# A change to a kernel

A Trainium2 kernel in Tile. Each change is traced through the code before it is run; then its result is given, and at the end why.

## The inputs

From the reference program:

~~~python
kernel_name = 'mk_adaln_d1_jaxref_r4_04c994'
~~~

The reference program's inputs, by name, type and shape:

~~~text
L0_attn_hidden_states: float32 [4, 512, 512]
L0_attn_Wq: float32 [512, 384]
L0_attn_Wk: float32 [512, 384]
L0_attn_Wv: float32 [512, 768]
L0_attn_Wa: float32 [512, 6]
L0_attn_Wb: float32 [512, 6]
L0_attn_Wg: float32 [512, 768]
L0_attn_Wo: float32 [768, 512]
L0_attn_conv_wq: float32 [384, 4]
L0_attn_conv_wk: float32 [384, 4]
L0_attn_conv_wv: float32 [768, 4]
L0_attn_A_log: float32 [6]
L0_attn_dt_bias: float32 [6]
L0_attn_norm_weight: float32 [128]
L0_ffn_w_gate: float32 [2048, 512]
L0_ffn_w_up: float32 [2048, 512]
L0_ffn_w_down: float32 [512, 2048]
L0_c: float32 [4, 512]
L0_wmod: float32 [512, 3072]
~~~

## The kernel

This version passes the check below. Lines that stand in the diff are not repeated here, as marked.

~~~python
from contextlib import ExitStack
import concourse.bass as bass
import concourse.tile as tile
from concourse import mybir
from concourse.masks import make_identity
from concourse._compat import with_exitstack
F32 = mybir.dt.float32
AF = mybir.ActivationFunctionType
ALU = mybir.AluOpType
AX = mybir.AxisListType
PSUM = bass.MemoryType.PSUM
DRAM = bass.MemoryType.DRAM
P = 128
B, T, D = 4, 512, 512
H, DK, DV = 6, 64, 128
FF = 2048
NT = T // P
C = 64
NC = T // C
S = 32
# ... lines 21 to 26 stand in the diff
FAR = -30000.0
NEVER = -3.0e38
@with_exitstack
def adaln_block(
    ctx: ExitStack,
    tc: tile.TileContext,
    x: bass.AP,
    w_q: bass.AP,
    w_k: bass.AP,
    w_v: bass.AP,
    w_ab: bass.AP,
    w_g: bass.AP,
    w_o: bass.AP,
    conv_q: bass.AP,
    conv_k: bass.AP,
    conv_v: bass.AP,
    a_log: bass.AP,
    dt_bias: bass.AP,
    norm_weight: bass.AP,
    w_gate_t: bass.AP,
    w_up_t: bass.AP,
    w_down_t: bass.AP,
    c_t: bass.AP,
    w_mod: bass.AP,
    out: bass.AP,
):
    nc = tc.nc
# ... lines 54 to 60 stand in the diff
    ident = const.tile([P, P], F32, name="ident")
    make_identity(nc, ident)
    eps = const.tile([P, 1], F32, name="eps")
# ... lines 64 to 77 stand in the diff
    pool.memset(blk[C:P, C:P], 1.0)
    upto = wpool.tile([P, P], F32, name="upto")
    pool.affine_select(
        out=upto, in_=blk, pattern=[[1, P]], compare_op=ALU.is_ge, fill=0.0, base=0,
        channel_multiplier=-1,
    )
    start = wpool.tile([P, NC, C + 1], F32, name="start")
    pool.memset(start, NEVER)
    for par in range(2):
        v = start[par * C : (par + 1) * C, par::2, 1:]
        pool.memset(v, 0.0)
        pool.affine_select(
# ... lines 90 to 96 stand in the diff
                t[lo : lo + C, :, 1, :], ident[lo : lo + C, None, lo : lo + C].broadcast_to([C, NT, C])
            )
    kpad = stat.tile([P, 2, NC, C], F32, name="kpad")
    pool.memset(kpad, 0.0)
    qpad = stat.tile([P, 2, NC + 1, C], F32, name="qpad")
    pool.memset(qpad, 0.0)
    for u in range(2):
        us = slice(u * C, (u + 1) * C)
        pool.tensor_copy(qpad[us, u, NC, :], ident[us, us])
    inv_t = [stat.tile([P, NC, 2, C], F32, name=f"inv_t{i}") for i in range(2)]
    for t in inv_t:
        pool.memset(t, 0.0)
    t11 = stat.tile([P, NC, 2, S], F32, name="t11")
    t22 = stat.tile([P, NC, 2, S], F32, name="t22")
    pool.memset(t11, 0.0)
    pool.memset(t22, 0.0)
    xs_ = stat.tile([P, NC, 2, C], F32, name="xs_")
    pool.memset(xs_, 0.0)
    for par in range(2):
        r0 = par * C + S
        pool.tensor_copy(
            xs_[r0 : r0 + S, :, par, S:], ident[r0 : r0 + S, None, r0 : r0 + S].broadcast_to([S, NC, S])
        )
    sc8 = [stat.tile([P, H, NC], F32, name=f"sc8_{i}") for i in range(2)]
    y8 = [stat.tile([P, H, NC], F32, name=f"y8_{i}") for i in range(2)]
    for i in range(2):
        pool.memset(sc8[i], 1.0)
        pool.memset(y8[i], 0.0)
    gd = [dr.tile([H, NC, C + 1], F32, name=f"gd{i}", bufs=1) for i in range(2)]
    yd = [dr.tile([H, NC, C], F32, name=f"yd{i}", bufs=1) for i in range(2)]
    far = stat.tile([H, NC, 1], F32, name="far")
    pool.memset(far, FAR)
    for t in gd:
# ... lines 130 to 136 stand in the diff
            pt = pm[:, : KD * B].rearrange("p (t b) -> p t b", b=B)
            for t in range(KD):
                for k in range(KD):
                    pe.matmul(
                        pt[:, t, :], wm[:, k, t * P : (t + 1) * P], sc_t[:, k, :],
                        start=(k == 0), stop=(k == KD - 1),
                    )
            vec.tensor_scalar_add(mod_t[:, MOD[j]], pt, 1.0 if j in (1, 4) else 0.0)
            return
        for k in range(KD):
            pe.matmul(pm[:B, :], sc_t[:, k, :], wm[:, k, :], start=(k == 0), stop=(k == KD - 1))
        val = w2.tile([P, D], F32, tag="acc", bufs=3, name=f"val{j}")[:B]
        vec.tensor_copy(val, pm[:B, :])
        mag = w2.tile([P, D], F32, tag="tmp", bufs=2, name=f"mag{j}")[:B]
        vec.scalar_tensor_tensor(mag, val, -1.0, val, ALU.mult, ALU.max)
        vec.tensor_scalar(val, val, 0.0, 2.0, ALU.is_ge, ALU.mult)
        vec.tensor_scalar_add(val, val, -1.0)
        vec.scalar_tensor_tensor(mag, mag, 0.25, val, ALU.max, ALU.mult)
        sp.dma_start(gate_d[j // 3], mag)
    modulation(1)
    modulation(0)
    def load(pool_, src, n, name, **kw):
        t = pool_.tile([P, KD, n], F32, name=name, **kw)
        sp.dma_start(t, src.rearrange("(k p) f -> p k f", p=P))
        return t
# ... lines 162 to 174 stand in the diff
        sp.dma_start(cw[nm], src.rearrange("(n p) i -> p n i", p=P))
    neg_a = wpool.tile([P, H], F32, name="neg_a")
    sp.dma_start(neg_a, a_log.partition_broadcast(P))
    act.activation(neg_a, neg_a, AF.Exp)
    pool.tensor_scalar(neg_a, neg_a, -1.0, None, ALU.mult)
    dtb = wpool.tile([P, H], F32, name="dtb")
# ... lines 181 to 219 stand in the diff
                pe.matmul(
                    pv[:, c, :], ht[:, k, c * P : (c + 1) * P], wab[:, k, :],
                    start=(k == 0), stop=(k == KD - 1),
                )
        def small(nm):
            return w2.tile([P, H, NT], F32, tag=nm, bufs=1, name=f"{nm}{b}")
        z, e, t, t2, s, beta = (small(n) for n in ("z", "e", "t", "t2", "s", "beta"))
        gy = w2.tile([P, 2, H, NT], F32, tag="gy", bufs=1, name=f"gy{b}")
        g, y = gy[:, 0], gy[:, 1]
        vec.tensor_tensor(
            z, pv[:, :, 0:H].rearrange("p c h -> p h c"),
            dtb[:, :, None].broadcast_to([P, H, NT]), ALU.add,
        )
        act.activation(beta, pv[:, :, H : 2 * H].rearrange("p c h -> p h c"), AF.Exp, scale=-1.0)
        vec.tensor_scalar_add(beta, beta, 1.0)
        vec.reciprocal(beta, beta)
        vec.scalar_tensor_tensor(e, z, -1.0, z, ALU.mult, ALU.max)
        act.activation(e, e, AF.Exp, scale=-1.0)
        vec.tensor_scalar_add(t, e, 2.0)
        vec.reciprocal(t, t)
        vec.tensor_mul(t, t, e)
        vec.tensor_mul(t2, t, t)
        vec.tensor_scalar_mul(s, t2, 1.0 / 17.0)
        for n in (15.0, 13.0, 11.0, 9.0, 7.0, 5.0, 3.0):
            vec.scalar_tensor_tensor(s, s, 1.0 / n, t2, ALU.add, ALU.mult)
        vec.scalar_tensor_tensor(s, s, 1.0, t, ALU.add, ALU.mult)
        vec.tensor_scalar_max(z, z, 0.0)
        vec.scalar_tensor_tensor(s, s, 2.0, z, ALU.mult, ALU.add)
        vec.tensor_tensor(g, s, neg_a[:, :, None].broadcast_to([P, H, NT]), ALU.mult)
# ... lines 249 to 255 stand in the diff
            for par in range(2):
                r = slice(par * C, (par + 1) * C)
                pool.tensor_scalar(dst[r, :, par::2], src[r], f, None, ALU.mult)
        pgt = ps.tile([P, 512], F32, tag="tr", bufs=1, name=f"pgt{b}")
        pe.transpose(pgt[: 2 * n, :P], gyf, ident)
        gyt = w2.tile([2 * n, P], F32, tag="gyt", bufs=1, name=f"gyt{b}")
        act.copy(gyt, pgt[: 2 * n, :P])
        sp.dma_start(
            gd[b % 2].rearrange("h (c a) i -> (h c) a i", a=2)[:, :, 1:],
            gyt[:n].rearrange("p (a i) -> p a i", a=2),
        )
        sp.dma_start(yd[b % 2].rearrange("h (c a) i -> (h c) (a i)", a=2), gyt[n:])
    def conv_silu(w, col, taps, tcol, ht, nm):
        pp = ps.tile([P, T], F32, tag="mm", name=f"pp_{nm}")
        for k in range(KD):
            pe.matmul(
                pp, w[:, k, col * P : (col + 1) * P], ht[:, k, :], start=(k == 0), stop=(k == KD - 1)
            )
        acc = w2.tile([P, T], F32, tag="acc", bufs=3, name=f"acc_{nm}")
        act.activation(acc, pp, AF.Copy, scale=taps[:, tcol, TAPS - 1 : TAPS])
        for i in range(1, TAPS):
            vec.scalar_tensor_tensor(
                acc[:, i:], pp[:, : T - i], taps[:, tcol, TAPS - 1 - i : TAPS - i], acc[:, i:],
                ALU.mult, ALU.add,
            )
        act.activation(acc, acc, AF.Silu)
        return acc
# ... lines 283 to 289 stand in the diff
        return sq
    ex, at = {}, {}
# ... lines 292 to 302 stand in the diff
                ef, ef, start.rearrange("p c i -> p (c i)"), FAR, ALU.add, ALU.max
            )
            act.activation(ef, ef, AF.Exp)
            pool.tensor_tensor(
                e[:, :, 1:], e[:, :, 1:], sc8[b % 2][:, h, :, None].broadcast_to([P, NC, C]), ALU.mult
            )
            ex[b, h] = e
        yield
        r = unit_norm(kt, 1.0, f"k{n}")
        kf = k_[:, :, 0::2, :]
        vec.tensor_mul(
            kf, kt.rearrange("p (c a i) -> p c a i", a=2, i=C), r.rearrange("p (c a i) -> p c a i", a=2, i=C)
        )
        for u in range(2):
# ... lines 317 to 328 stand in the diff
                    start=True, stop=True,
                )
            vec.tensor_tensor(
                a[:, u * NT : (u + 1) * NT].rearrange("p g a i -> p (g a) i"),
                pa.rearrange("p c (a i) -> p (c a) i", a=2), ex[b, 2 * p + u][:, :, 1:], ALU.mult,
            )
        half = H * NT * 4 // NP
        for r in range(4):
            rows = slice(r * S, (r + 1) * S)
            sp.dma_start(
                ad[b][p * half : (p + 1) * half].rearrange("(g r) j i -> r j g i", r=4)[r],
                a[rows, :, r // 2, (r % 2) * S : (r % 2 + 1) * S],
            )
# ... lines 342 to 350 stand in the diff
        yield
        for j in range(1, S - 1):
            m = S - 1 - j
            v = tmp[:, : m * j].rearrange("p (i c) -> p i c", c=j)
            vec.tensor_tensor(
                v, pm[:, j, j + 1 :, None].broadcast_to([n, m, j]),
                t[:, j : j + 1, :j].broadcast_to([n, m, j]), ALU.mult,
            )
            vec.tensor_add(t[:, j + 1 :, :j], t[:, j + 1 :, :j], v)
            if j % 5 == 0:
                yield
        vec.tensor_copy(pm, t.rearrange("p i c -> p c i"))
        td[b] = dr.tile([n, S, S], F32, tag="td", name=f"td{b}")
        ttd[b] = dr.tile([n, S, S], F32, tag="ttd", name=f"ttd{b}")
        sp.dma_start(td[b], t)
# ... lines 366 to 390 stand in the diff
            h = 2 * p + u
            for par in range(2):
                sp.dma_start(
# ... lines 394 to 400 stand in the diff
            us = slice(u * C, (u + 1) * C)
            eng = vec if u == 0 else pool
            eng.tensor_mul(
                qpad[us, u, :NC, :], qt[us].rearrange("p (c i) -> p c i", i=C),
                r[us].rearrange("p (c i) -> p c i", i=C),
            )
        yield
        vts = []
        for u in range(2):
            vts.append(conv_silu(wv, u, cw["v"], 2 * p + u, ht, f"v{n}_{u}"))
            yield
        rs = []
        for half in range(2):
            rt = w2.tile([P, 2, 2, 2, DV], F32, tag="r", bufs=3, name=f"r{n}_{half}")
            pvt = ps.tile([P, 2, 2, P], F32, tag="tr", bufs=1, name=f"pvt{n}_{half}")
            for u in range(2):
                for c in range(2):
                    cs = slice((2 * half + c) * P, (2 * half + c + 1) * P)
                    pe.transpose(pvt[:, u, c, :], vts[u][:, cs], ident)
            for par in range(2):
                rows = slice(par * C, (par + 1) * C)
                act.activation(
                    rt[rows, :, par].rearrange("p c u v -> p u c v"), pvt[rows], AF.Copy, scale=-1.0
                )
            if half == 0:
                pool.memset(rt[C:P, 0, 0], 0.0)
            rs.append(rt)
        yield
        ls, yk = {}, {}
        for u in range(2):
# ... lines 431 to 442 stand in the diff
                    l[:, :, 1:3, :], pcr[:, :, :, 0, :],
                    e[:, cs, 1:].rearrange("p (c a) i -> p c a i", a=2), ALU.mult,
                )
                vec.tensor_tensor(
                    l[:, :, 0:4:3, :], pcr[:, :, :, 1, :],
                    e[:, cs, C : C + 1].rearrange("p (c a) i -> p c a i", a=2).broadcast_to([P, 2, 2, C]),
                    ALU.mult,
                )
                y = w2.tile([P, 4, C], F32, tag="yk", bufs=4, name=f"yk{n}_{u}_{half}")
                vec.tensor_tensor(
                    y, pc[:, :, 1, :], y8[b % 2][:, h, cs, None].broadcast_to([P, 4, C]), ALU.mult
                )
                ls[u, half], yk[u, half] = l, y
            yield
        sg = w2.tile([P, 2, T], F32, tag="sg", bufs=1, name=f"sg{n}")
        for u in range(2):
            pg = ps.tile([P, T], F32, tag="mm", name=f"pg{n}_{u}")
            for k in range(KD):
                pe.matmul(
                    pg, wg[:, k, u * DV : (u + 1) * DV], ht[:, k, :], start=(k == 0), stop=(k == KD - 1)
                )
            act.activation(sg[:, u, :], pg, AF.Silu)
            yield
        it = inv_t[(NP * b + p) % 2]
        third = H * NT * 4 // NP
        tb, ttb = (
            t[b][p * third : (p + 1) * third].rearrange("(g r) i c -> r i g c", r=4) for t in (td, ttd)
        )
        for par in range(2):
            r0 = par * C
# ... lines 473 to 490 stand in the diff
                    pw[:, c], yk[u, half][:, 2 * i : 2 * i + 2, :], it[:, u * NT + c],
                    start=True, stop=True,
                )
            gs = slice(u * NT, (u + 1) * NT)
            vec.tensor_copy(it[C:P, gs, 0, :], pw[0:C, :, 0, :])
            act.copy(it[0:C, gs, 1, :], pw[C:P, :, 1, :])
        yield
        return dict(b=b, p=p, r=rs, l=ls, it=it, sg=sg)
    def scan(st, ot):
        b, p = st["b"], st["p"]
        n = f"{b}_{p}"
        rs, it = st["r"], st["it"]
        for half in range(2):
            o = w2.tile([P, 2, 2, DV], F32, tag="o", bufs=2, name=f"o{n}_{half}")
            for i in range(4):
                c = 4 * half + i
                t, par = divmod(i, 2)
# ... lines 508 to 518 stand in the diff
                        start=True, stop=True,
                    )
                if c < NC - 1:
                    nh, ni = divmod(c + 1, 4)
# ... lines 523 to 529 stand in the diff
            vec.tensor_reduce(ms, osq, AX.X, ALU.add)
            act.activation(ms, ms, AF.Sqrt, scale=1.0 / DV, bias=eps)
            vec.reciprocal(ms, ms)
            pool.tensor_tensor(of, of, ms[:, :, None].broadcast_to([P, 4, DV]), ALU.mult)
            pot = ps.tile([P, 2, 2, P], F32, tag="tr", bufs=1, name=f"pot{n}_{half}")
            for u in range(2):
                for t in range(2):
                    pe.transpose(pot[:, u, t, :], o[:, t, u, :], ident)
            hs = slice(half * 2 * P, (half + 1) * 2 * P)
            vec.scalar_tensor_tensor(
                ot[:, 2 * p : 2 * p + 2, hs], pot.rearrange("p u t v -> p u (t v)"), nw,
                st["sg"][:, :, hs], ALU.mult, ALU.mult,
# ... lines 542 to 662 stand in the diff
    import concourse.bacc as bacc
    from concourse.bass_utils import run_bass_kernel_spmd
    a = {k: np.asarray(v) for k, v in inputs.items()}
    laid_out = [
        ("x", a[_PRE + "hidden_states"]),
        ("w_q", a[_PRE + "Wq"]),
        ("w_k", a[_PRE + "Wk"]),
        ("w_v", a[_PRE + "Wv"]),
        ("w_ab", np.concatenate([a[_PRE + "Wa"], a[_PRE + "Wb"]], axis=1)),
        ("w_g", a[_PRE + "Wg"]),
        ("w_o", a[_PRE + "Wo"]),
        ("conv_q", a[_PRE + "conv_wq"]),
        ("conv_k", a[_PRE + "conv_wk"]),
        ("conv_v", a[_PRE + "conv_wv"]),
        ("a_log", a[_PRE + "A_log"]),
        ("dt_bias", a[_PRE + "dt_bias"]),
        ("norm_weight", a[_PRE + "norm_weight"]),
        ("w_gate_t", a["L0_ffn_w_gate"].T),
        ("w_up_t", a["L0_ffn_w_up"].T),
        ("w_down_t", a["L0_ffn_w_down"].T),
        ("c_t", a["L0_c"].T),
        ("w_mod", a["L0_wmod"]),
    ]
    nc = bacc.Bacc("TRN2", target_bir_lowering=False, num_devices=1)
    arrays, args = {}, []
    for name, v in laid_out:
        v = np.ascontiguousarray(v)
        arrays[f"in_{name}_dram"] = v
        args.append(
            nc.dram_tensor(f"in_{name}_dram", v.shape, mybir.dt.from_np(v.dtype), kind="ExternalInput").ap()
        )
    out = nc.dram_tensor("out_dram", (B, T, D), F32, kind="ExternalOutput").ap()
    with tile.TileContext(nc) as tc:
        adaln_block(tc, *args, out)
    r = run_bass_kernel_spmd(nc, [arrays], core_ids=[0])
    return r.results[0]["out_dram"]
~~~

## The check

Each version is built for the chip and then run in the instruction-level simulator with its race detector on. The run must end, and the outputs must be finite and agree with the reference within bounds. A version can fail by a data race, a semaphore race, a deadlock, NaN or inf, wrong values, a read of memory that it has not written, or a refusal by the build. The simulator fills memory that was never written with NaN and refuses most reads of bytes that still belong to an earlier tile. Tile gives a tile its slot at its first write; tiles of one tag take their slots in the order in which the code first writes them, while other ready work may be reordered; a deadlock over slots is found when the kernel is built.

## Change 1, to the kernel above

~~~diff
--- before.py
+++ after.py
@@ -21,6 +21,7 @@
 KD = D // P
 NP = H // 2
 NF = FF // P
+NQ = 4
 TAPS = 4
 EPS = 1e-5
 G_FLOOR = -1000.0
@@ -54,7 +55,6 @@
     vec, act, pool, pe, sp = nc.vector, nc.scalar, nc.gpsimd, nc.tensor, nc.sync
     const = ctx.enter_context(tc.tile_pool(name="const", bufs=1))
     dram = ctx.enter_context(tc.tile_pool(name="dram", bufs=1, space=DRAM))
-    xmid = [dram.tile([T, D], F32, name=f"xmid{b}") for b in range(B)]
     gate_d = dram.tile([2, B, D], F32, name="gate_d")
     sc_t = const.tile([P, KD, B], F32, name="sc_t")
     sp.dma_start(sc_t, c_t.rearrange("(k p) b -> p k b", p=P))
@@ -64,14 +64,13 @@
     pool.memset(eps, EPS)
     mod_t = const.tile([P, 4, KD, B], F32, name="mod_t")
     MOD = {0: 0, 1: 1, 3: 2, 4: 3}
-    attn = ExitStack()
-    wpool = attn.enter_context(tc.tile_pool(name="wpool", bufs=1))
-    stat = attn.enter_context(tc.tile_pool(name="stat", bufs=1))
-    big = attn.enter_context(tc.tile_pool(name="big", bufs=2))
-    w1 = attn.enter_context(tc.tile_pool(name="w1", bufs=1))
-    w2 = attn.enter_context(tc.tile_pool(name="w2", bufs=2))
-    dr = attn.enter_context(tc.tile_pool(name="dr", bufs=2, space=DRAM))
-    ps = attn.enter_context(tc.tile_pool(name="ps", bufs=2, space=PSUM))
+    wpool = ctx.enter_context(tc.tile_pool(name="wpool", bufs=1))
+    stat = ctx.enter_context(tc.tile_pool(name="stat", bufs=1))
+    w1 = ctx.enter_context(tc.tile_pool(name="w1", bufs=1))
+    w2 = ctx.enter_context(tc.tile_pool(name="w2", bufs=2))
+    fp = ctx.enter_context(tc.tile_pool(name="fp", bufs=2))
+    dr = ctx.enter_context(tc.tile_pool(name="dr", bufs=2, space=DRAM))
+    ps = ctx.enter_context(tc.tile_pool(name="ps", bufs=2, space=PSUM))
     blk = wpool.tile([P, P], F32, name="blk")
     pool.memset(blk, 0.0)
     pool.memset(blk[0:C, 0:C], 1.0)
@@ -90,7 +89,7 @@
             out=v, in_=v, pattern=[[0, NC // 2], [1, C]], compare_op=ALU.is_equal, fill=NEVER,
             base=0, channel_multiplier=-1,
         )
-    ki = [stat.tile([P, NT, 3, C], F32, name=f"ki{i}") for i in range(4)]
+    ki = [stat.tile([P, NT, 3, C], F32, name=f"ki{i}") for i in range(NP)]
     for t in ki:
         for lo in (0, C):
             pool.tensor_copy(
@@ -130,7 +129,7 @@
         sp.dma_start(t[:, :, 0:1], far)
     act.activation(sc_t, sc_t, AF.Silu)
     def modulation(j):
-        wm = big.tile([P, KD, D], F32, tag="big", name=f"wm{j}")
+        wm = w1.tile([P, KD, D], F32, tag="ht0" if j == 0 else "ht1", name=f"wm{j}")
         sp.dma_start(wm, w_mod[:, j * D : (j + 1) * D].rearrange("(k p) f -> p k f", p=P))
         pm = ps.tile([P, 512], F32, tag="mm", name=f"pm{j}")
         if j in MOD:
@@ -162,13 +161,12 @@
     def load_x(b):
         ts = []
         for c in range(NT):
-            t = w2.tile([P, D], F32, tag="xt", bufs=4, name=f"xt{b}_{c}")
+            t = w2.tile([P, D], F32, tag="xn", bufs=4, name=f"xt{b}_{c}")
             sp.dma_start(t, x[b, c * P : (c + 1) * P, :])
             ts.append(t)
         return ts
     x0 = load_x(0)
     wab = load(wpool, w_ab, 2 * H, "wab")
-    wk = load(wpool, w_k, H * DK, "wk")
     cw = {}
     for nm, src, n in (("q", conv_q, NP), ("k", conv_k, NP), ("v", conv_v, H)):
         cw[nm] = wpool.tile([P, n, TAPS], F32, name=f"conv_{nm}")
@@ -181,39 +179,40 @@
     sp.dma_start(dtb, dt_bias.partition_broadcast(P))
     nw = wpool.tile([P, 1], F32, name="nw")
     sp.dma_start(nw, norm_weight.rearrange("(p o) -> p o", o=1))
-    wq = load(wpool, w_q, H * DK, "wq")
-    wo = wpool.tile([P, H, D], F32, name="wo")
-    sp.dma_start(wo, w_o.rearrange("(h p) f -> p h f", p=P))
-    def gate_rows(wp, which, b):
-        g = wp.tile([P, D], F32, tag="gate", bufs=1, name=f"gate{which}_{b}")
+    def gate_rows(which, b):
+        g = w1.tile([P, D], F32, tag=f"gate{which}", name=f"gate{which}_{b}")
         sp.dma_start(g, gate_d[which, b].partition_broadcast(P))
         return g
-    def normed_t(pp, wp, hp, b, which, xts, inplace):
-        ht = hp.tile([P, KD, T], F32, tag="big", name=f"ht{which}_{b}")
+    def normed_t(b, which, xts):
+        ht = w1.tile([P, KD, T], F32, tag=f"ht{which}", name=f"ht{which}_{b}")
+        xns = []
         for c in range(NT):
             xt = xts[c]
-            st = wp.tile([P, vec.BN_STATS_DIM], F32, tag="st", name=f"st{which}_{b}_{c}")
+            st = w2.tile([P, vec.BN_STATS_DIM], F32, tag="st", name=f"st{which}_{b}_{c}")
             vec.bn_stats(st, xt)
-            mv = wp.tile([P, vec.BN_AGGR_DIM], F32, tag="mv", name=f"mv{which}_{b}_{c}")
+            mv = w2.tile([P, vec.BN_AGGR_DIM], F32, tag="mv", name=f"mv{which}_{b}_{c}")
             vec.bn_aggr(mv, st)
-            rstd = wp.tile([P, 1], F32, tag="rstd", name=f"rstd{which}_{b}_{c}")
+            rstd = w2.tile([P, 1], F32, tag="rstd", name=f"rstd{which}_{b}_{c}")
             act.activation(rstd, mv[:, 1:2], AF.Sqrt, bias=eps)
             vec.reciprocal(rstd, rstd)
-            xn = xt if inplace else wp.tile([P, D], F32, tag="xn", name=f"xn{which}_{b}_{c}")
+            xn = xt
+            if which == 1:
+                xn = w2.tile([P, D], F32, tag="xn", bufs=4, name=f"xn{b}_{c}")
             vec.tensor_scalar(xn, xt, mv[:, 0:1], rstd, ALU.subtract, ALU.mult)
-            pt = pp.tile([P, KD, P], F32, tag="tr", bufs=1, name=f"pxt{which}_{b}_{c}")
-            for k in range(KD):
-                pe.transpose(pt[:, k, :], xn[:, k * P : (k + 1) * P], ident)
-            for k in range(KD):
-                act.activation(
-                    ht[:, k, c * P : (c + 1) * P], pt[:, k, :], AF.Identity,
-                    bias=mod_t[:, 2 * which, k, b : b + 1],
-                    scale=mod_t[:, 2 * which + 1, k, b : b + 1],
-                )
+            xns.append(xn)
+            yield
+        for k in range(KD):
+            pt = ps.tile([P, NT, P], F32, tag="tr", bufs=1, name=f"pxt{which}_{b}_{k}")
+            for c in range(NT):
+                pe.transpose(pt[:, c, :], xns[c][:, k * P : (k + 1) * P], ident)
+            act.activation(
+                ht[:, k, :], pt.rearrange("p c i -> p (c i)"), AF.Identity,
+                bias=mod_t[:, 2 * which, k, b : b + 1], scale=mod_t[:, 2 * which + 1, k, b : b + 1],
+            )
             yield
         return ht
     def head_scalars(b, ht):
-        pab = ps.tile([P, 512], F32, tag="prep", name=f"pab{b}")
+        pab = ps.tile([P, 512], F32, tag="mm", name=f"pab{b}")
         pv = pab[:, : NT * 2 * H].rearrange("p (c h) -> p c h", h=2 * H)
         for c in range(NT):
             for k in range(KD):
@@ -249,7 +248,7 @@
         vec.tensor_scalar_max(g, g, G_FLOOR)
         n = H * NT
         gyf = gy.rearrange("p a h c -> p (a h c)")
-        pd = ps.tile([P, 512], F32, tag="prep", name=f"pd{b}")
+        pd = ps.tile([P, 512], F32, tag="mm", name=f"pd{b}")
         pe.matmul(pd[:, :n], upto, gyf[:, :n], start=True, stop=True)
         act.activation(gyf[:, n:], pd[:, :n], AF.Exp)
         for dst, src, f in ((sc8[b % 2], beta, -1.0), (y8[b % 2], y, 1.0)):
@@ -283,7 +282,7 @@
     def unit_norm(t, scale, nm):
         sq = w2.tile([P, T], F32, tag="sq", bufs=1, name=f"sq_{nm}")
         pool.tensor_mul(sq, t, t)
-        pn = ps.tile([P, T], F32, tag="prep", name=f"pn_{nm}")
+        pn = ps.tile([P, T], F32, tag="mm", name=f"pn_{nm}")
         pe.matmul(pn, blk, sq, start=True, stop=True)
         act.activation(sq, pn, AF.Sqrt, scale=scale)
         vec.reciprocal(sq, sq)
@@ -292,11 +291,12 @@
     ad, td, ttd = {}, {}, {}
     def keys(b, p, ht):
         n = f"{b}_{p}"
-        k_ = ki[(NP * b + p) % 4]
-        kt = conv_silu(wk, p, cw["k"], p, ht, f"k{n}")
+        k_ = ki[p]
+        wk = load(w2, w_k[:, p * P : (p + 1) * P], P, f"wk{n}", tag="wkq")
+        kt = conv_silu(wk, 0, cw["k"], p, ht, f"k{n}")
         for u in range(2):
             h = 2 * p + u
-            e = w2.tile([P, NC, C + 1], F32, tag="ex", bufs=7, name=f"ex{b}_{h}")
+            e = w2.tile([P, NC, C + 1], F32, tag="ex", bufs=H, name=f"ex{b}_{h}")
             ef = e.rearrange("p c i -> p (c i)")
             sp.dma_start(ef, gd[b % 2][h].rearrange("c i -> (c i)").partition_broadcast(P))
             vec.tensor_tensor_scan(
@@ -317,12 +317,12 @@
             us = slice(u * C, (u + 1) * C)
             pool.tensor_copy(kpad[us, u].rearrange("p (c a) i -> p c a i", a=2), kf[us])
         yield
-        a = w2.tile([P, NC, 2, C], F32, tag="at", bufs=4, name=f"at{n}")
+        a = w2.tile([P, NC, 2, C], F32, tag="at", bufs=NP, name=f"at{n}")
         at[b, p] = a
         if p == 0:
             ad[b] = dr.tile([H * NT * 4, S, S], F32, tag="ad", name=f"ad{b}")
         for u in range(2):
-            pa = ps.tile([P, NT, P], F32, tag="prep", name=f"pa{n}_{u}")
+            pa = ps.tile([P, NT, P], F32, tag="mm", name=f"pa{n}_{u}")
             for c in range(NT):
                 pe.matmul(
                     pa[:, c, :], kpad[:, u, 2 * c : 2 * c + 2, :], k_[:, c, 0::2, :],
@@ -342,9 +342,9 @@
         yield
     def inverses(b):
         n = H * NT * 4
-        pm = w1.tile([n, S, S], F32, tag="pm", name=f"pm_{b}")
+        pm = w2.tile([P, S, S], F32, tag="r", bufs=3, name=f"pm_{b}")[:n]
         sp.dma_start(pm, ad[b])
-        t = w1.tile([n, S, S], F32, tag="ti", name=f"ti_{b}")
+        t = w2.tile([P, S, S], F32, tag="r", bufs=3, name=f"ti_{b}")[:n]
         tmp = w1.tile([n, S * S // 4], F32, tag="tip", name=f"tip_{b}")
         vec.tensor_copy(t, pm.rearrange("p j i -> p i j"))
         vec.memset(t.rearrange("p i j -> p (i j)")[:, :: S + 1], 1.0)
@@ -366,25 +366,17 @@
         sp.dma_start(ttd[b], pm)
         yield
     hts = {}
-    def ahead(b, part):
-        if part == 0:
-            xts = x0 if b == 0 else load_x(b)
-            hts[b] = yield from normed_t(ps, w2, big, b, 0, xts, True)
-            head_scalars(b, hts[b])
-            if b == 0:
-                for j in (2, 3, 4, 5):
-                    modulation(j)
-            yield
-            yield from keys(b, 0, hts[b])
-        elif part == 1:
-            yield from keys(b, 1, hts[b])
-            yield from keys(b, 2, hts[b])
-        else:
-            yield from inverses(b)
+    def first_part(b):
+        hts[b] = yield from normed_t(b, 0, x0 if b == 0 else load_x(b))
+        head_scalars(b, hts[b])
+        yield
+        for p in range(NP):
+            yield from keys(b, p, hts[b])
     def prepare(b, p):
         n = f"{b}_{p}"
         ht = hts[b]
-        k_ = ki[(NP * b + p) % 4]
+        k_ = ki[p]
+        wq = load(w2, w_q[:, p * P : (p + 1) * P], P, f"wq{n}", tag="wkq")
         wv = load(w2, w_v[:, p * 2 * DV : (p + 1) * 2 * DV], 2 * DV, f"wv{n}", tag="wvg", bufs=3)
         wg = load(w2, w_g[:, p * 2 * DV : (p + 1) * 2 * DV], 2 * DV, f"wg{n}", tag="wvg", bufs=3)
         for u in range(2):
@@ -394,7 +386,7 @@
                     ex[b, h][(1 - par) * C : (2 - par) * C, par::2, 1:],
                     yd[b % 2][h, par::2, :].partition_broadcast(C),
                 )
-        qt = conv_silu(wq, p, cw["q"], p, ht, f"q{n}")
+        qt = conv_silu(wq, 0, cw["q"], p, ht, f"q{n}")
         yield
         r = unit_norm(qt, float(DK), f"q{n}")
         for u in range(2):
@@ -431,12 +423,12 @@
             h = 2 * p + u
             e = ex[b, h]
             for half in range(2):
-                pc = ps.tile([P, 4, 2, C], F32, tag="prep", name=f"pc{n}_{u}_{half}")
+                pc = ps.tile([P, 4, 2, C], F32, tag="mm", name=f"pc{n}_{u}_{half}")
                 for i in range(4):
                     c = 4 * half + i
                     lhs = k_[:, c // 2, c % 2 : c % 2 + 2, :]
                     pe.matmul(pc[:, i], lhs, qpad[:, u, c : NC + 1 : NC - c, :], start=True, stop=True)
-                l = w2.tile([P, 2, 4, C], F32, tag="l", bufs=6, name=f"l{n}_{u}_{half}")
+                l = w2.tile([P, 2, 4, C], F32, tag="l", bufs=5, name=f"l{n}_{u}_{half}")
                 cs = slice(4 * half, 4 * half + 4)
                 pcr = pc.rearrange("p (c a) s i -> p c a s i", a=2)
                 vec.tensor_tensor(
@@ -473,18 +465,18 @@
             sp.dma_start(t11[r0 : r0 + S, :, par, :], tb[2 * par])
             sp.dma_start(t22[r0 + S : r0 + C, :, par, :], ttb[2 * par + 1])
             sp.dma_start(it[r0 : r0 + S, :, par, :S], ttb[2 * par])
-        px = ps.tile([P, NC, 2, S], F32, tag="prep", name=f"px{n}")
+        px = ps.tile([P, NC, 2, S], F32, tag="mm", name=f"px{n}")
         for g in range(NC):
             pe.matmul(px[:, g], at[b, p][:, g], t11[:, g], start=True, stop=True)
         act.copy(xs_[:, :, :, :S], px)
         yield
-        pxt = ps.tile([P, NC, 2, S], F32, tag="prep", name=f"pxt{n}")
+        pxt = ps.tile([P, NC, 2, S], F32, tag="mm", name=f"pxt{n}")
         for g in range(NC):
             pe.matmul(pxt[:, g], xs_[:, g], t22[:, g], start=True, stop=True)
         act.copy(it[:, :, :, S:], pxt)
         yield
         for u in range(2):
-            pw = ps.tile([P, NT, 2, C], F32, tag="prep", name=f"pw{n}_{u}")
+            pw = ps.tile([P, NT, 2, C], F32, tag="mm", name=f"pw{n}_{u}")
             for c in range(NT):
                 half, i = divmod(c, 2)
                 pe.matmul(
@@ -508,11 +500,11 @@
                 tok = slice(par * C, (par + 1) * C)
                 cha = slice((1 - par) * C, (2 - par) * C)
                 r = rs[half][:, t, par]
-                pf = ps.tile([P, 2, DV], F32, tag="seq", bufs=3, name=f"pf{n}_{c}")
+                pf = ps.tile([P, 2, DV], F32, tag="seq", bufs=2, name=f"pf{n}_{c}")
                 for u in range(2):
                     pe.matmul(pf[:, u], it[:, u * NT + c // 2], r[:, u], start=True, stop=True)
                 act.copy(r[tok], pf[tok])
-                pm = ps.tile([P, 2, DV], F32, tag="seq", bufs=3, name=f"pm{n}_{c}")
+                pm = ps.tile([P, 2, DV], F32, tag="seq", bufs=2, name=f"pm{n}_{c}")
                 for u in range(2):
                     pe.matmul(
                         pm[:, u], st["l"][u, half][:, t, 2 * par : 2 * par + 2, :], r[:, u],
@@ -523,7 +515,7 @@
                     vec.tensor_copy(rs[nh][tok, ni // 2, ni % 2], pm[tok])
                 act.copy(o[tok, t], pm[cha])
                 yield
-            osq = w2.tile([P, 4, DV], F32, tag="osq", bufs=1, name=f"osq{n}_{half}")
+            osq = w2.tile([P, 4, DV], F32, tag="sq", bufs=1, name=f"osq{n}_{half}")
             of = o.rearrange("p t u v -> p (t u) v")
             pool.tensor_mul(osq, of, of)
             ms = w2.tile([P, 4], F32, tag="ms", name=f"ms{n}_{half}")
@@ -542,121 +534,123 @@
             )
             yield
     def project(b, ot):
-        ga = gate_rows(w2, 0, b)
+        ga = gate_rows(0, b)
+        wos = []
+        for p in range(NP):
+            t = w2.tile([P, 2, D], F32, tag="wvg", bufs=3, name=f"wo{b}_{p}")
+            sp.dma_start(t, w_o[p * 2 * DV : (p + 1) * 2 * DV, :].rearrange("(h p) f -> p h f", p=P))
+            wos.append(t)
+        mids[b] = []
         for c in range(NT):
-            xr = w2.tile([P, D], F32, tag="xt", bufs=4, name=f"xr{b}_{c}")
-            sp.dma_start(xr, x[b, c * P : (c + 1) * P, :])
+            xm = fp.tile([P, D], F32, tag="xm", bufs=4, name=f"xm{b}_{c}")
+            sp.dma_start(xm, x[b, c * P : (c + 1) * P, :])
             pw = ps.tile([P, D], F32, tag="mm", name=f"pwo{b}_{c}")
             for h in range(H):
                 pe.matmul(
-                    pw, ot[:, h, c * P : (c + 1) * P], wo[:, h, :], start=(h == 0), stop=(h == H - 1)
+                    pw, ot[:, h, c * P : (c + 1) * P], wos[h // 2][:, h % 2, :],
+                    start=(h == 0), stop=(h == H - 1),
                 )
             tmp = w2.tile([P, D], F32, tag="tmp", bufs=2, name=f"tmpa{b}_{c}")
             vec.tensor_mul(tmp, pw, ga)
-            pool.tensor_add(tmp, tmp, xr)
-            sp.dma_start(xmid[b][c * P : (c + 1) * P, :], tmp)
-            yield
+            pool.tensor_add(xm, xm, tmp)
+            mids[b].append(xm)
+            yield
+    def feed_forward(b):
+        xm = mids[b]
+        ht = yield from normed_t(b, 1, xm)
+        gb = gate_rows(1, b)
+        hids, wdn = {}, {}
+        def down(q):
+            for c in range(NT):
+                pd = ps.tile([P, D], F32, tag="ffn", bufs=3, name=f"pd{b}_{q}_{c}")
+                for i in range(NQ):
+                    pe.matmul(
+                        pd, hids[q, i][:, c * P : (c + 1) * P], wdn[q, i // 2][:, i % 2, :],
+                        start=(i == 0), stop=(i == NQ - 1),
+                    )
+                tmp = w2.tile([P, D], F32, tag="tmp", bufs=2, name=f"tmpf{b}_{q}_{c}")
+                vec.tensor_mul(tmp, pd, gb)
+                pool.tensor_add(xm[c], xm[c], tmp)
+                if q == NF // NQ - 1:
+                    sp.dma_start(out[b, c * P : (c + 1) * P, :], xm[c])
+                yield
+        for i in range(NF):
+            q, j = divmod(i, NQ)
+            cs = slice(i * P, (i + 1) * P)
+            w = fp.tile([P, 2, KD, P], F32, tag="fw", bufs=3, name=f"wgu{b}_{i}")
+            for a, src in enumerate((w_gate_t, w_up_t)):
+                sp.dma_start(w[:, a], src[:, cs].rearrange("(k p) f -> p k f", p=P))
+            if j % 2 == 1:
+                wd = fp.tile([P, 2, D], F32, tag="fwd", bufs=2, name=f"wdn{b}_{i}")
+                sp.dma_start(
+                    wd, w_down_t[(i - 1) * P : (i + 1) * P, :].rearrange("(j p) d -> p j d", p=P)
+                )
+                wdn[q, j // 2] = wd
+            pgu = []
+            for a in range(2):
+                pj = ps.tile([P, T], F32, tag="ffn", bufs=3, name=f"pgu{b}_{i}_{a}")
+                for k in range(KD):
+                    pe.matmul(pj, w[:, a, k, :], ht[:, k, :], start=(k == 0), stop=(k == KD - 1))
+                pgu.append(pj)
+            hid = fp.tile([P, T], F32, tag="hid", bufs=6, name=f"hid{b}_{i}")
+            act.activation(hid, pgu[0], AF.Silu)
+            vec.tensor_mul(hid, hid, pgu[1])
+            hids[q, j] = hid
+            yield
+            if j == 0 and q > 0:
+                yield from down(q - 1)
+        yield from down(NF // NQ - 1)
+    mids = {}
+    def stepped(gens):
+        got = [None] * len(gens)
+        left = dict(enumerate(gens))
+        while left:
+            for i, gen in list(left.items()):
+                try:
+                    next(gen)
+                except StopIteration as e:
+                    got[i] = e.value
+                    del left[i]
+                    continue
+                yield
+        return got
     def together(gens, steps):
-        got = [None] * len(gens)
         left = dict(enumerate(gens))
         while left:
             for i, gen in list(left.items()):
                 try:
                     for _ in range(steps[i]):
                         next(gen)
-                except StopIteration as e:
-                    got[i] = e.value
+                except StopIteration:
                     del left[i]
-        return got
     outs = {}
     def second_half(st):
         b, p = st["b"], st["p"]
         if p == 0:
             outs[b] = w1.tile([P, H, T], F32, tag="ot", name=f"ot{b}")
         yield from scan(st, outs[b])
-        if p == NP - 1:
-            yield from project(b, outs[b])
-    def chain(*gens):
-        for g in gens:
-            yield from g
-    together([chain(*(ahead(0, i) for i in range(3)))], (1,))
-    ready = together([prepare(0, 0)], (1,))[0]
-    for i in range(B * NP):
-        b, p = divmod(i, NP)
-        gens, steps = [second_half(ready)], [1]
-        if i + 1 < B * NP:
-            gens.append(prepare(*divmod(i + 1, NP)))
-            steps.append(1)
-        if b + 1 < B:
-            gens.append(ahead(b + 1, p))
-            steps.append(1)
-        if p == NP - 1:
-            together(gens[2:], (1,))
-            gens, steps = gens[:2], steps[:2]
-        got = together(gens, steps)
-        ready = got[1] if len(got) > 1 else None
-    attn.close()
-    def load_ffn(pool_, i):
-        cs = slice(i * P, (i + 1) * P)
-        tiles = []
-        for nm, src in (("wgt", w_gate_t), ("wup", w_up_t)):
-            t = pool_.tile([P, KD, P], F32, name=f"{nm}{i}")
-            sp.dma_start(t, src[:, cs].rearrange("(k p) f -> p k f", p=P))
-            tiles.append(t)
-        t = pool_.tile([P, D], F32, name=f"wdn{i}")
-        sp.dma_start(t, w_down_t[cs, :])
-        return [*tiles, t]
-    with ExitStack() as ffn:
-        fw = ffn.enter_context(tc.tile_pool(name="fw", bufs=1))
-        fh = ffn.enter_context(tc.tile_pool(name="fh", bufs=2))
-        f2 = ffn.enter_context(tc.tile_pool(name="f2", bufs=2))
-        pf_ = ffn.enter_context(tc.tile_pool(name="pf", bufs=3, space=PSUM))
-        def load_mid(b):
-            ts = []
-            for c in range(NT):
-                t = f2.tile([P, D], F32, tag="xt", bufs=8, name=f"xm{b}_{c}")
-                sp.dma_start(t, xmid[b][c * P : (c + 1) * P, :])
-                ts.append(t)
-            return ts
-        xm = load_mid(0)
-        weights = [load_ffn(fw, i) for i in range(NF)]
-        for b in range(B):
-            if b > 0:
-                xm = load_mid(b)
-            ht = together([normed_t(pf_, f2, fh, b, 1, xm, False)], (1,))[0]
-            gb = gate_rows(f2, 1, b)
-            acc = [
-                pf_.tile([P, D], F32, tag=f"acc{c}", bufs=1, name=f"pacc{b}_{c}") for c in range(NT)
-            ]
-            def down(i, hid):
-                for c in range(NT):
-                    pe.matmul(
-                        acc[c], hid[:, c * P : (c + 1) * P], weights[i][2],
-                        start=(i == 0), stop=(i == NF - 1),
-                    )
-            last = None
-            for i in range(NF):
-                pgu = []
-                for j in range(2):
-                    pj = pf_.tile([P, T], F32, tag="mm", name=f"pgu{b}_{i}_{j}")
-                    for k in range(KD):
-                        pe.matmul(
-                            pj, weights[i][j][:, k, :], ht[:, k, :],
-                            start=(k == 0), stop=(k == KD - 1),
-                        )
-                    pgu.append(pj)
-                if last is not None:
-                    down(i - 1, last)
-                hid = f2.tile([P, T], F32, tag="hid", bufs=3, name=f"hid{b}_{i}")
-                act.activation(hid, pgu[0], AF.Silu)
-                vec.tensor_mul(hid, hid, pgu[1])
-                last = hid
-            down(NF - 1, last)
-            for c in range(NT):
-                y = f2.tile([P, D], F32, tag="y", bufs=3, name=f"y{b}_{c}")
-                vec.tensor_mul(y, acc[c], gb)
-                pool.tensor_add(y, y, xm[c])
-                sp.dma_start(out[b, c * P : (c + 1) * P, :], y)
+    def attention(b):
+        yield from first_part(b)
+        ready = yield from stepped([inverses(b), prepare(b, 0)])
+        if b == 0:
+            for j in (2, 3, 4, 5):
+                modulation(j)
+        for p in range(NP):
+            gens = [second_half(ready[-1])]
+            if p + 1 < NP:
+                gens.append(prepare(b, p + 1))
+            ready = yield from stepped(gens)
+    for b in range(B + 1):
+        gens, steps = [], []
+        if b < B:
+            gens.append(attention(b))
+            steps.append(5)
+        if b > 0:
+            gens.append(feed_forward(b - 1))
+            steps.append(2)
+        together(gens, steps)
+        if b < B:
+            together([project(b, outs[b])], (1,))
 _PRE = "L0_attn_"
 def kernel(**inputs):
     import numpy as np
~~~

### Trace

1. The diff, in order.
   - `NQ = 4` is added. `xmid` goes. The pools `big`, `fw`, `fh`, `f2`, `pf` are replaced by w1, w2, `fp` and one `ps`, all open to the end.
   - `ki` has 3 tiles. `wm` uses tags ht0/ht1. x tiles use tag xn, 4 slots. wk/wq are loaded per pair (tag wkq), wo per pair (tag wvg).
   - `normed_t` transposes by k, with [P, NT, P] tiles in tr. PSUM tag prep becomes mm, seq has 2 slots, ffn has 3.
   - ex has 6 slots, at 3, l 5. pm/ti move into tag r; osq moves into tag sq.
   - `project` keeps its result in xm. `feed_forward` runs in quarters of four hidden blocks. `stepped`, `attention` and a new driver order the work.

2. PSUM banks: mm 2, tr 1, seq 2, ffn 3 make 8, of 8. pxt, pgu and pd are each 512 fp32, one bank. `pf` [P, 2, DV] takes one padded bank.

3. SBUF bytes per partition, with 32-byte padding.
   - const: 512+32+256+64 = 864.
   - wpool: 512+512+2080+192+64+64+96+32+32+32 = 3616.
   - stat: ki 9216, kpad 4096, qpad 4608, inv_t 8192, t11/t22 4096, xs_ 4096, sc8/y8 768, far 32 = 35104.
   - w1: ht 16384, gates 4096, tip 1024, ot 12288 = 33792.
   - w2: xn 8192, st/mv/rstd 192, acc 6144, tmp 4096, six smalls 576, gy 192, gyt 512, sq 2048, wkq 4096, ex 12480, at 12288, r 12288, wvg 12288, l 10240, yk 4096, sg 4096, o 4096, ms 64 = 97984.
   - fp: xm 8192, fw 12288, fwd 8192, hid 12288 = 40960.
   - The total is 212320. The Trainium skill (SBUF) gives 224 KiB less 16 KiB of scratch, about 208 KiB = 212992. The sum leaves about 500 bytes: thin, but it fits. The passing attention phase adds up to 211328 by the same count.

4. Does `prepare(b, 0)` look up `td[b]` before `inverses(b)` sets it? `inverses` yields once after the memset, then at j = 5, 10, 15, 20, 25, 30, so `td[b]` is set on its 8th step. `prepare` yields after qt, qpad, v0, v1, r, two ls steps and two sg steps, so it reaches `for t in (td, ttd)` on its 10th. `inverses` also goes first in each round. The key exists, and the DRAM tile is already written in trace order.

5. Tag r, 3 slots: pm, ti, r_0 fill them; r_1 (round 5) must wait for pm or ti, whose last reads are traced in round 8. Is there a cycle? `inverses` uses only the DMA from `ad[b]`, VectorE work, tip and DMAs into td/ttd. It takes nothing from tr, mm or later r tiles, so it finishes while r_1 and `pvt` in tr wait. Sizes agree: 2·2·2·128 = 32·32 = 1024 words. `[:n]` gives 96 rows, and the DMA from `ad[b]` writes all of them.

6. Tag l, 5 slots, pair p scanned while p+1 is prepared. The old tiles hold 4; the new (0,0) takes the fifth. The new (0,1) and (1,0) take what scan half 0 frees. The new (1,1), traced in round 7, needs an old half-1 tile, last read at c = 7 in round 9. Its `pc` holds an mm bank meanwhile. Chunks 5 to 7 need seq, rs, `it` and o, none of them behind mm. Two seq banks suffice: pf(c) frees at `act.copy(r[tok], pf[tok])`, pm(c) at its copies. The wait resolves. It resembles the sg wait already there: sg(p+1) in round 8 waits for the read of sg(p) in round 10.

7. With sg pending, pg_0 and pg_1 hold both mm banks, and px now queues behind them. The release is the multiply reading `pot` half 1. It needs tr (free after pvt) and osq in tag sq. The order of sq is unit_norm's tile (round 2), osq_0 (round 5), osq_1 (round 10); the first ends with the qpad products, which need no mm bank held by pg. No cycle forms.

8. Tag xn between `attention(b)` and `feed_forward(b-1)`. Turn 1: attention takes 5 steps, loading xt0..3, normalising four and transposing k = 0. Then feed_forward asks for xn_0 and xn_1, which wait until xt tiles are last read at k = 3 in turn 2. Those transposes precede any pxt1 in tr, and st/mv/rstd for xt were traced earlier. Nothing in attention waits on the feed-forward tiles there.

9. `normed_t` arithmetic: `pt[:, c, :]` takes token block c of features k; flattened it is T columns with features on partitions, so `mod_t[:, 2*which+1, k, b]` is the right [P, 1] scale. For which = 1, indices 2 and 3 come from modulation 3 and 4, traced inside `attention(0)`, before `feed_forward(0)`. gate_d[0] and gate_d[1], from j = 2 and 5, are also written before `project(0)`.

10. Weights. wk slice p has 128 columns, so `conv_silu(wk, 0, cw["k"], p, ...)` selects the former column block with the same taps. `wos[h // 2][:, h % 2, :]` holds rows h·128 onward. ki[p] is overwritten only by keys(b+1, p), traced after prepare(b, p). ex needs 6 and at needs 3 per batch; the next batch starts after the last reads.

11. Feed-forward. wd at i = 1 covers rows 0..255 as wdn[0, 0]; i = 3 gives wdn[0, 1]. At i = 4 hid(1,0) is the fifth of 6, then down(0) reads four hids; the next wd is written at i = 5. The last quarter is q = 3 from the closing call, and only it stores. `start=(i == 0)`, `stop=(i == NQ - 1)` form a closed group in each pd tile. Adding gated quarters to xm equals the old sum up to fp32 rounding. Is xm altered before normalisation reads it? All four reads stand before any `pool.tensor_add(xm[c], ...)`. That add takes SBUF operands only, legal for GpSimd; PSUM is read by VectorE and ScalarE.

12. Carry-over. xm(b) is written by project(b) after feed_forward(b-1) is drained by `together`. ot(b) is read by project(b) before second_half of b+1 writes ot. `mids = {}` runs before any call. `ready[-1]` is prepare's dict for each p used; at p = 2 no further scan uses it.

13. Weighing: no printed line gives an unwritten read or an unordered access. The riskiest new accesses are the fifth l slot and r_1 behind `inverses`, closed by the scan's seq-only needs and by `inverses` needing only its own tiles. The next risk is space, with about 500 bytes left. The forecast is a pass, with a build refusal or a slot deadlock as the remaining doubts.

Verdict before the run: it passes the check (chance of passing: 80 in 100).

### Result

The version passed the check. It also gave the right result on a Trainium2 chip.

## Why change 1 passed

A near version deadlocked:

~~~text
DeadlockException: Deadlock detected!
Tile wm2_332 (needed by I-333, InstDMACopy from kernel.py::133) is waiting for a slot of tag 'ht0' of pool 'w1' (bufs=1); all of that tag's slots are held by ht0_0_215.
Tile wm5_387 (needed by I-388, InstDMACopy from kernel.py::133) is waiting for a slot of tag 'ht1' of pool 'w1' (bufs=1); all of that tag's slots are held by wm3_347.
Tile wk0_2_501 (needed by I-502, InstDMACopy from kernel.py::159) is waiting for a slot of tag 'wkq' of pool 'w2' (bufs=2); all of that tag's slots are held by wk0_0_402, wk0_1_452.
[cut]
~~~

From that version to this one (the hunks that bear on the fault; 3 others are left out):

~~~diff
--- before.py
+++ after.py
@@ -130,5 +130,5 @@
     act.activation(sc_t, sc_t, AF.Silu)
     def modulation(j):
-        wm = w1.tile([P, KD, D], F32, tag=f"ht{j % 2}", name=f"wm{j}")
+        wm = w1.tile([P, KD, D], F32, tag="ht0" if j == 0 else "ht1", name=f"wm{j}")
         sp.dma_start(wm, w_mod[:, j * D : (j + 1) * D].rearrange("(k p) f -> p k f", p=P))
         pm = ps.tile([P, 512], F32, tag="mm", name=f"pm{j}")
@@ -370,7 +370,4 @@
         hts[b] = yield from normed_t(b, 0, x0 if b == 0 else load_x(b))
         head_scalars(b, hts[b])
-        if b == 0:
-            for j in (2, 3, 4, 5):
-                modulation(j)
         yield
         for p in range(NP):
@@ -633,9 +630,10 @@
             outs[b] = w1.tile([P, H, T], F32, tag="ot", name=f"ot{b}")
         yield from scan(st, outs[b])
-        if p == NP - 1:
-            yield from project(b, outs[b])
     def attention(b):
         yield from first_part(b)
         ready = yield from stepped([inverses(b), prepare(b, 0)])
+        if b == 0:
+            for j in (2, 3, 4, 5):
+                modulation(j)
         for p in range(NP):
             gens = [second_half(ready[-1])]
~~~

The easiest place to break was the late modulation matrices, which now share single-slot tags with the activations. In the near version, `tag=f"ht{j % 2}"` sends wm2 to `ht0`, where `ht0_0_215` still sits. The message names exactly that wait.

The rest of the cycle is likely. pm2 has tag `mm`, and its matmuls need wm2. Tiles of one tag are first written in code order, so the `pp` tile of every later `conv_silu` stands behind pm2. Those convolutions are remaining readers of ht0_0. The wait of `wk0_2_501` on wk0_0 and wk0_1 fits, since their convolutions are stuck too. wm5 waits for wm3, whose pm3 also follows pm2.

Here `tag="ht0" if j == 0 else "ht1"` keeps wm2 to wm5 off ht0. wm1 has left `ht1`, and ht1_0 is first written in `feed_forward(0)`, so the four matrices pass through that slot in turn. Moving the calls after `prepare(b, 0)` would not suffice alone (not run): pairs 1 and 2 still read ht0_0 behind pm2. The earlier kernel had two slots of `big`, leaving one beside ht0_0.

The deciding rule, that a tile takes its slot at its first write and that tiles of one tag are first written in code order, comes from the stated check; the single slot is the `bufs=1` of `w1`, and the message confirms the wait.

The trace in hindsight. The pass was reached through sound checks of other places: tag r (step 5), l (step 6), sg and mm (step 7), xn (step 8). The wait that stopped the near version was never tested. Step 1 only lists "`wm` uses tags ht0/ht1", and step 9 checks that modulation comes before its readers, not whether wm2 to wm5 can get a slot while ht0_0 lives. The recount gives 212320 bytes, about 500 left, and 211328 for the earlier attention phase; td is set on step 8 and looked up on step 10. The result settles the doubts of step 13: the space fits and no slot cycle remains.

To carry over. When a temporary is moved into a single-slot tag shared with a long-lived tile, check whether that tile's remaining readers need another tag's slot, such as a PSUM bank, that is queued behind the temporary's own consumer.
